# A change to a kernel

A Trainium2 kernel in raw Bass. Each change is traced through the code before it is run; then its result is given, and at the end why.

## The inputs

The reference program's inputs, by name, type and shape:

~~~text
x: float32 [16, 128, 256]
ctx_1024: float32 [16, 128, 256]
mask_Bx1xS2_ik1: int32 [16, 1, 128]
L0_ffn_in_proj_w: float32 [4, 768, 256]
L0_ffn_in_proj_b: float32 [4, 768]
L0_ffn_out_proj_w: float32 [4, 256, 256]
L0_ffn_out_proj_b: float32 [4, 256]
L0_ffn_ln1_w: float32 [4, 256]
L0_ffn_ln1_b: float32 [4, 256]
L0_ffn_lin1_w: float32 [4, 1024, 256]
L0_ffn_lin1_b: float32 [4, 1024]
L0_ffn_lin2_w: float32 [4, 256, 1024]
L0_ffn_lin2_b: float32 [4, 256]
L0_ffn_ln2_w: float32 [4, 256]
L0_ffn_ln2_b: float32 [4, 256]
L0_ffn_gate_w: float32 [4, 256]
L0_ffn_gate_b: float32 [4]
L1_xattn_Wq: float32 [256, 256]
L1_xattn_bq: float32 [256]
L1_xattn_Wk: float32 [256, 256]
L1_xattn_bk: float32 [256]
L1_xattn_Wv: float32 [256, 256]
L1_xattn_bv: float32 [256]
L1_xattn_Wo: float32 [256, 256]
L1_xattn_bo: float32 [256]
L1_ffn_index_b: int32 [512]
L1_ffn_index_t: int32 [512]
L1_ffn_sw1: float32 [128, 256]
L1_ffn_sb1: float32 [128]
L1_ffn_sw2: float32 [128, 256]
L1_ffn_sb2: float32 [128]
L1_ffn_sw3: float32 [256, 128]
L1_ffn_sb3: float32 [256]
L1_ffn_s_ln_g: float32 [128]
L1_ffn_s_ln_b: float32 [128]
L1_ffn_sg_w: float32 [1, 256]
L1_ffn_sg_b: float32 [1]
L1_ffn_eg_w: float32 [8, 256]
L1_ffn_eg_b: float32 [8]
L1_ffn_exp_bias: float32 [8]
L1_ffn_ew1: float32 [8, 128, 256]
L1_ffn_eb1: float32 [8, 128]
L1_ffn_ew2: float32 [8, 128, 256]
L1_ffn_eb2: float32 [8, 128]
L1_ffn_ew3: float32 [8, 256, 128]
L1_ffn_eb3: float32 [8, 256]
L1_ffn_sel_ln_g: float32 [128]
L1_ffn_sel_ln_b: float32 [128]
~~~

## The kernel

This version passes the check below. Parts that the changes do not touch are left out, as marked.

~~~python
import concourse.bass as bass
from concourse import mybir
from contextlib import ExitStack
B, S, D = 16, 128, 256
KC = D // 128
H, HD = 16, 16
E, TOPK = 4, 2
DFF = 1024
FC = DFF // 128
EM, HM, M = 8, 128, 512
MT = M // 128
UNITS = B * TOPK
# ... lines 13 to 19 left out
W_ALL = E * W_EXP
WCH = W_ALL // B
# ... lines 22 to 41 left out
def encoder_kernel(nc, x_d, ctx_d, mask_d, w_d, wc_d, vec_d, vc_d, b1_d, gw_d, gb_d, tw_d, tvec_d, tg_d, tb_d,
# ... lines 43 to 47 left out
    ds = bass.ds
    stack = ExitStack()
    with stack:
        def sb(name, shape, dt=f32):
            return stack.enter_context(nc.sbuf_tensor(name, shape, dt))
        ps = stack.enter_context(nc.psum_tensor("ps", [128, 8, 512], f32))
        x = sb("x", [128, B * D])
        w_hi = sb("w_hi", [128, W_ALL], bf16)
        w_lo = sb("w_lo", [128, W_ALL], bf16)
# ... lines 57 to 62 left out
        ones = sb("ones", [128, 128])
        gmean = sb("gmean", [128, KC, B])
# ... lines 65 to 84 left out
        ybo = sb("ybo", [128, 2, D])
        t1 = sb("t1", [128, D])
        ctxb = sb("ctxb", [128, 2, D])
        oT = ctxb[:, :, :].rearrange("p j (a q) -> p (j a) q", q=128)
        ctxc = sb("ctxc", [128, D])
        x1 = sb("x1", [128, D])
        x1b = sb("x1b", [128, D])
# ... lines 92 to 96 left out
        t2 = sb("t2", [128, D])
        y2 = sb("y2", [128, D])
# ... lines 99 to 103 left out
        stage = sb("stage", [128, 2, WCH])
        kraw = vec[:, 0:K_ALL]
        gl = h[:, 0:12 * B * E].rearrange("p (k j) -> p k j", j=B * E)
        gprod = h[:, 768:768 + KC * B * E].rearrange("p (c b e) -> p c b e", b=B, e=E)
        gs = h[:, 896:896 + 8 * B].rearrange("p (k b) -> p k b", b=B)
        wc_raw = pT[:, :, :].rearrange("p h q -> p (h q)")
        stage_b = stage[:, :, :].rearrange("p a w -> p (a w)").bitcast(bf16)
        wc_hi, wc_lo = stage_b[:, 0:W_CAUS], stage_b[:, W_CAUS:2 * W_CAUS]
        vc = stage[:, :, :].rearrange("p a w -> p (a w)")[:, W_CAUS:W_CAUS + 4 * D]
        tstage = vec[:, R_STAGE:R_STAGE + 2 * TCH].rearrange("p (a w) -> p a w", a=2)
        tvec = vec[:, R_TVEC:R_TVEC + U_ALL]
        acc, fin = x1b, x1
        comb = vec[:, R_COMB:R_COMB + MT * 3 * D]
        row_i = vec[:, R_ROWI:R_ROWI + 2 * M].rearrange("p (a m) -> p a m", a=2).bitcast(i32)
        row_f = vec[:, R_ROWF:R_ROWF + 2 * M].rearrange("p (a m) -> p a m", a=2)
        finD = vec[:, R_FIN:R_FIN + MT * D]
        pos = vec[:, R_POS:R_POS + M]
# ... lines 121 to 130 stand in the diff
        (a_stats, a_var, a_veps, a_rstd, a_q, a_T, a_hi, a_split, a_s, a_m01, a_neg, a_sm, a_sn, a_max, a_bias,
         a_p, a_pT, a_pTs, a_pv, a_rsum, a_keep, a_x, a_gstats, a_gvar, a_gveps, a_grstd, a_g, a_gm, a_gmean) = (
            sem("a_" + n) for n in ("stats", "var", "veps", "rstd", "q", "T", "hi", "split", "s", "m01", "neg", "sm",
                                    "sn", "max", "bias", "p", "pT", "pTs", "pv", "rsum", "keep", "x", "gstats", "gvar",
                                    "gveps", "grstd", "g", "gm", "gmean"))
        g_prod, g_log, g_fill, g_dve, g_exp, g_ready = (
            sem("g_" + n) for n in ("prod", "log", "fill", "dve", "exp", "ready"))
        (y_stats, y_var, y_veps, y_rstd, y_ready, yT_psum, yT_hi, yT_ready) = (
            sem("y_" + n) for n in ("stats", "var", "veps", "rstd", "ready", "T_psum", "T_hi", "T_ready"))
        (qk_psum, v_psum, qk_sb, v_sb, qkT_psum, qkT_hi, qk_split, s_psum, m_max, m_hi, m_split, mT_psum, mT_sb, st_psum,
         pT_a, pT_b, oT_psum, oT_sb, o_row, o_rsum, o_sb, oo_psum, oo_hi, oo_split, proj_psum, ybo_ready) = (
            sem(n) for n in ("qk_psum", "v_psum", "qk_sb", "v_sb", "qkT_psum", "qkT_hi", "qk_split", "s_psum", "m_max", "m_hi",
                             "m_split", "mT_psum", "mT_sb", "st_psum", "pT_a", "pT_b", "oT_psum", "oT_sb", "o_row",
                             "o_rsum", "o_sb", "oo_psum", "oo_hi", "oo_split", "proj_psum", "ybo_ready"))
# ... lines 145 to 152 left out
        c_ctx, tw_in0, tw_in1, tw_hi, tw_lo, s_comb, s_shared, s_out = (
            sem("c_" + n) for n in ("ctx", "tw_in0", "tw_in1", "tw_hi", "tw_lo", "comb", "shared", "out"))
# ... lines 155 to 161 left out
        d_yT, d_yhi, d_ysplit, d_gl, d_gb, d_ge, d_sel, d_diff, d_we, d_oT, d_oTs, d_bias, d_bias_sb, d_h = (
            a_T, a_hi, a_split, a_s, a_bias, a_p, a_max, a_keep, a_pTs, a_pT, a_m01, a_pv, a_neg, a_gm)
        d_hsel, d_e, d_var, d_veps, d_rstd, d_gn, d_gg, d_z, d_zT, d_zhi, d_zsplit, d_o, d_fin = (
            a_x, a_rsum, a_var, a_veps, a_rstd, a_q, a_g, a_sm, a_sn, a_gstats, a_gvar, a_grstd, a_gmean)
        d_y = a_gveps
# ... lines 167 to 172 left out
        gidx = sb("gidx", [128, MT], i32)
        sidx = sb("sidx", [128, MT], i32)
        dg = sb("dg", [128, 10, EM + 1])
        dsm = sb("dsm", [128, 8])
        ohT = ooh[0:EM, :, :].rearrange("p c k -> p (c k)").bitcast(f32)
        bsel = qk
        hsel = o
        de = y2
        ident = cst[:, C_ID:C_ID + 128]
        mask_eo = [cst[:, C_ME:C_ME + 1], cst[:, C_MO:C_MO + 1]]
        att = ps[:, 0:4, :].rearrange("p g (s k) -> p g s k", k=128)
        selb = kst[:, K_SEL:K_SEL + 512].rearrange("p (s k) -> p s k", k=128)
        causb = kst[:, K_CS:K_CS + 256].rearrange("p (s k) -> p s k", k=128)
        halves = cst[:, C_HALF:C_HALF + 1]
# ... lines 187 to 206 stand in the diff
                sp.dma_start(b1f[half], b1_d[:, 512 * half:512 * half + 512]).then_inc(b1_in, 16)
            sp.wait_ge(cst_ready, 1)
# ... lines 209 to 227 stand in the diff
            sp.wait_ge(yT_psum, B + 2)
            sp.dma_start(ctxc[:, :], ctx_d[:, 2 * D:3 * D]).then_inc(c_ctx, 16)
            sp.wait_ge(y2_ready, UNITS)
            sp.dma_start(tstage[:, 0, :], tw_d[:, 0:TCH]).then_inc(tw_in0, 16)
            sp.dma_start(tstage[:, 1, :], tw_d[:, TCH:2 * TCH]).then_inc(tw_in1, 16)
            sp.dma_start(tvec, tvec_d.broadcast_to([128, U_ALL])).then_inc(tvec_in, 16)
            sp.dma_start(tg[:, :, :], tg_d).then_inc(tg_in, 16)
            sp.dma_start(pos, pos_d.broadcast_to([128, M])).then_inc(idx_in, 16)
            sp.dma_start(idx_i[:, 0, :], ib_d).then_inc(idx_in, 16)
            sp.dma_start(idx_i[:, 1, :], it_d).then_inc(idx_in, 16)
            sp.dma_start(row_i[:, 0, :], ibr_d.broadcast_to([128, M])).then_inc(idx_in, 16)
            sp.dma_start(row_i[:, 1, :], itr_d.broadcast_to([128, M])).then_inc(idx_in, 16)
            def next_weights(c, j):
                sp.wait_ge(tw_lo, c - 1)
                sp.dma_start(tstage[:, j, :], tw_d[:, ds(c * TCH, TCH)]).then_inc(tw_in1 if j else tw_in0, 16)
            def next_context(b):
                sp.wait_ge(yT_psum, b + B)
                sp.dma_start(ctxc[:, :], ctx_d[:, ds(b * D, D)]).then_inc(c_ctx, 16)
            def put_tokens(b):
                sp.wait_ge(s_y, b + C1)
                sp.dma_start(comb_d[ds(b * S, S), 0:D], x[:, ds(b * D, D)]).then_inc(s_comb, 16)
                sp.dma_start(comb_d[ds(b * S, S), D:2 * D], t1[:, :]).then_inc(s_comb, 16)
            def put_shared(b):
                sp.wait_ge(s_sum, b + C1)
                sp.dma_start(comb_d[ds(b * S, S), 2 * D:3 * D], acc[:, :]).then_inc(s_shared, 16)
                sp.dma_start(out[ds(b * S, S), :], fin[:, :]).then_inc(s_out, 16)
# ... lines 254 to 259 left out
            with sp.Fori(1, B // 2 - 2) as j:
# ... lines 261 to 278 left out
            sp.wait_ge(s_out, 16 * B)
            sp.wait_ge(d_out, 16 * MT)
        @block.tensor
        def _(pe):
            mm = nc.tensor.matmul
            def transposed(src, bank, c0, n):
                for j in range(n):
                    last = nc.tensor.transpose(ps[:, bank, c0 + 128 * j:c0 + 128 * (j + 1)], src(j), ident)
                return last
            def split_products(dst, lhs_hi, lhs_lo, rhs_hi, rhs_lo, chunks, first=True, final=True):
                for j in range(chunks):
                    mm(dst, lhs_hi(j), rhs_hi(j), start=(first and j == 0), stop=False)
                    mm(dst, lhs_lo(j), rhs_hi(j), start=False, stop=False)
                    last = mm(dst, lhs_hi(j), rhs_lo(j), start=False, stop=(final and j == chunks - 1))
# ... lines 293 to 323 stand in the diff
                          start=(c == 0), stop=(c == KC - 1))
            last.then_inc(g_log, 1)
            def prep(k, with_ctx, bank=4):
                pe.wait_ge(y_ready, k + 1)
                last = transposed(lambda c: y[:, 128 * c:128 * c + 128], bank, 0, KC)
                if with_ctx:
                    pe.wait_ge(c_ctx, (k - (B - 1)) * 16)
                    last = transposed(lambda c: ctxc[:, 128 * c:128 * c + 128], bank, 256, KC)
                last.then_inc(yT_psum, 1)
            def w_of(base, wh, wl, off, stride, width):
                return (lambda c: wh[:, ds(base + off + c * stride, width)],
                        lambda c: wl[:, ds(base + off + c * stride, width)])
            def yT(src):
                return (lambda c: ycT_hi[:, src + c, :]), (lambda c: ycT_lo[:, src + c, :])
            PROJ_QKV, PROJ_CAUSAL = 12, 18
            def projection(n, k, base, i):
# ... lines 340 to 347 left out
                else:
# ... lines 349 to 351 left out
                    off, width, wh, wl = base + (W_QKV + kind * D + c * 3 * D), (D if kind == 2 else 2 * D), w_hi, w_lo
# ... lines 353 to 356 left out
                ins = mm(dst, lhs, rhs, start=(c == 0 and part == 0), stop=(c == KC - 1 and part == 2))
# ... lines 358 to 364 left out
            def scores(n, causal):
                pe.wait_ge(qkT_hi, n + 1)
                if causal:
                    for g in range(4):
                        mm(ps[:, g, :], identb[:, :], causb[:, 0:1, :].broadcast_to([128, 4, 128]),
                           start=True, stop=False)
                for c in range(KC):
                    for g in range(4):
                        r = slice(32 * g, 32 * g + 32)
                        last = mm(att[:, g, 2 * c:2 * c + 2, :], qh[r, c, :], khm[r, c, :, :],
                                  start=not causal, stop=(not causal or c == KC - 1))
                last.then_inc(s_psum, 1)
# ... lines 377 to 380 left out
            def scores_T(n, causal, beside=lambda slot: None):
                pe.wait_ge(qk_split, n + 1)
                pe.wait_ge(mT_sb, n + 1)
                if causal:
                    for g in range(4):
                        mm(ps[:, g, :], identb[:, :], causb[:, 1:2, :].broadcast_to([128, 4, 128]),
                           start=True, stop=False)
                for c in range(KC):
                    for s in range(2):
                        terms = ((khm, qh), (khm, ql), (klm, qh), (None, None))
                        for k, (kt, qt) in enumerate(terms):
                            for g in range(4):
# ... lines 393 to 396 left out
                                last = mm(att[:, g, 2 * c + s, :], lhs, rhs, start=(not causal and k == 0), stop=stop)
                            if 4 * (2 * c + s) + k == 15:
                                last.then_inc(st_psum, 1)
                            beside(4 * (2 * c + s) + k)
            def values(n, bank):
                pe.wait_ge(v_sb, n + 1)
                for g in range(4):
# ... lines 404 to 407 left out
                    for c in range(KC):
                        for s in range(2):
                            hd = head(g, c, s)
                            a, j = hd // 4, hd % 4
                            last = mm(ps[32 * j:32 * j + 32, bank, 128 * a:128 * a + 128], v[:, hd, :],
                                      pT[:, 4 * g + 2 * c + s, :], start=True, stop=True)
                last.then_inc(oT_psum, 1)
# ... lines 415 to 422 left out
            def out_proj(n, base):
                pe.wait_ge(oo_split, n + 1)
                w = w_of(0, wc_hi, wc_lo, W_OUT, D, D) if base is None else w_of(base, w_hi, w_lo, W_OUT, D, D)
                split_products(ps[:, 5, 0:D], lambda c: ooh[:, c, :], lambda c: ool[:, c, :], *w,
                               KC).then_inc(proj_psum, 1)
            def x1_transposes(n):
                pe.wait_ge(x1_ready, n + 1)
                transposed(lambda c: x1[:, 128 * c:128 * c + 128], 6, 0, KC).then_inc(x1T_psum, 1)
            def hidden(n, half, base, e):
# ... lines 432 to 438 left out
                mm(dst, kst[0:64, ds(e * 128 + K_ROW, 128)], b1hl[:, 512 * half:512 * half + 512],
                   start=True, stop=False)
                for c in range(KC):
                    mm(dst, xh[:, c, :], w(w_hi, c), start=False, stop=False)
                    mm(dst, xh[:, c, :], w(w_lo, c), start=False, stop=False)
                if half == 0:
                    pe.wait_ge(x1T_split, n + 1)
                for c in range(KC):
                    last = mm(dst, xl[:, c, :], w(w_hi, c), start=False, stop=(c == KC - 1))
                last.then_inc(h_b if half else h_a, 1)
# ... lines 449 to 452 left out
            def second(n, j0, j1, base):
# ... lines 454 to 457 left out
                last = split_products(ps[:, 7, 0:D], lambda j: hh[:, j0 + j, :], lambda j: hl[:, j0 + j, :],
                                      lambda j: w_hi[:, ds(base + (W_L2 + (j0 + j) * D), D)],
                                      lambda j: w_lo[:, ds(base + (W_L2 + (j0 + j) * D), D)],
                                      j1 - j0, first=(j0 == 0), final=(j1 == FC))
                if j1 == FC:
                    last.then_inc(ff_psum, 1)
# ... lines 464 to 512 left out
            pe.wait_ge(w_lo_ready, B)
            pe.wait_ge(w_hi_ready, B)
# ... lines 515 to 536 left out
            with pe.Fori(1, B - 1) as b:
# ... lines 538 to 547 left out
            def sh_transposes(f):
                pe.wait_ge(s_y, f + C1)
                transposed(lambda c: t1[:, 128 * c:128 * c + 128], 7, 0, KC).then_inc(s_yT, 1)
            def sh_hidden(f):
                pe.wait_ge(s_ysplit, f + C1)
                split_products(ps[:, 7, 256:256 + 2 * HM], lambda c: xh[:, c, :], lambda c: xl[:, c, :],
                               *w_of(0, w_hi, w_lo, T_S12, 2 * HM, 2 * HM), KC).then_inc(s_h, 1)
# ... lines 555 to 557 left out
            def sh_out(g):
                pe.wait_ge(s_zsplit, g + C1)
                split_products(ps[:, 6, 0:D], lambda c: hh[:, 0, :], lambda c: hl[:, 0, :],
                               *w_of(0, w_hi, w_lo, T_S3, D, D), 1).then_inc(s_o, 1)
# ... lines 562 to 604 left out
            with pe.Fori(2, B - 2) as b:
# ... lines 606 to 614 left out
            with pe.Fori(0, MT) as t:
# ... lines 616 to 620 left out
                for q in range(4):
                    last = split_products(ps[:, q, :], lambda c: xh[:, c, :], lambda c: xl[:, c, :],
                                          lambda c: w_hi[:, T_E12 + c * 2048 + 512 * q:T_E12 + c * 2048 + 512 * q + 512],
                                          lambda c: w_lo[:, T_E12 + c * 2048 + 512 * q:T_E12 + c * 2048 + 512 * q + 512], KC)
                last.then_inc(d_h, 1)
# ... lines 626 to 628 left out
                mm(ps[:, 7, :], ohT, tb, start=True, stop=True).then_inc(d_bias, 1)
# ... lines 630 to 632 left out
                for q in range(4):
                    last = split_products(ps[:, q, :], lambda c: hh[:, 0, :], lambda c: hl[:, 0, :],
                                          lambda c: w_hi[:, T_E3 + 512 * q:T_E3 + 512 * q + 512],
                                          lambda c: w_lo[:, T_E3 + 512 * q:T_E3 + 512 * q + 512], 1)
                last.then_inc(d_o, 1)
        @block.scalar
        def _(act):
            A = nc.scalar.activation
            def copy(dst, src):
                return nc.scalar.copy(dst, src)
            act.wait_ge(cst_in, 16)
            copy(identb[:, :], ident)
            act.wait_ge(kst_in, 16)
            copy(kst[:, :], kraw).then_inc(cst_ready, 1)
            act.wait_ge(b1_zero, 1)
            act.wait_ge(b1_in, 32)
            copy(b1hl[0:E, 0:512], b1f[0])
            copy(b1hl[0:E, 512:1024], b1f[1]).then_inc(b1_hi, 1)
            with act.Fori(0, B // 2) as i:
                n = [i * 2 + (j + 1) for j in range(2)]
                for j in range(2):
                    act.wait_ge(a_T, n[j])
                    copy(yca_hi[j][:, 0:4, :], ps[:, 4 * j, :].rearrange("p (c k) -> p c k", k=128)).then_inc(a_hi, 1)
                act.wait_ge(w_in0, i * 16 + 16)
                copy(w_hi[:, ds(i * (2 * WCH), WCH)], stage[:, 0, :]).then_inc(w_hi_ready, 1)
                for j in range(2):
                    act.wait_ge(a_bias, n[j])
                    A(ta[j][:, 0:128], ta[j][:, 128:256], ACT.Exp, bias=mx[:, 8 * j + 1:8 * j + 2], scale=SCALE_A,
# ... lines 661 to 664 left out
                act.wait_ge(w_in1, i * 16 + 16)
                copy(w_hi[:, ds(i * (2 * WCH) + WCH, WCH)], stage[:, 1, :]).then_inc(w_hi_ready, 1)
            act.wait_ge(wc_in, 16)
            act.wait_ge(w_lo_ready, B)
# ... lines 669 to 674 left out
            def qk_hi(n):
# ... lines 676 to 678 left out
                for s in range(2):
                    last = A(khm[:, :, s, :], kk, ACT.Copy, scale=mask_eo[s])
                last.then_inc(qkT_hi, 1)
# ... lines 682 to 729 left out
            with act.Fori(1, B - 1) as b:
# ... lines 731 to 735 left out
            def tw(c, turn, j):
                act.wait_ge(tw_in1 if j else tw_in0, turn * 16)
                copy(w_hi[:, ds(c * TCH, TCH)], tstage[:, j, :]).then_inc(tw_hi, 1)
# ... lines 739 to 771 left out
            with act.Fori(1, B // 2 - 1) as i:
# ... lines 773 to 781 left out
            with act.Fori(0, MT) as t:
# ... lines 783 to 798 left out
        def _(dve):
            tt, ts, stt, cp = (nc.vector.tensor_tensor, nc.vector.tensor_scalar, nc.vector.scalar_tensor_tensor,
                               nc.vector.tensor_copy)
            def stats(src, i, n, done_stats, done_var):
                nc.vector.memset(junk[:, 0:1], 0.0)
                nc.vector.bn_stats(st[:, i, :], src).then_inc(done_stats, 1)
                dve.wait_ge(done_stats, n + 1)
                nc.vector.memset(junk[:, 1:2], 0.0)
                nc.vector.bn_aggr(mv[:, i, :], st[:, i, :]).then_inc(done_var, 1)
            def normalized(dst, src, i):
                return ts(dst, src, mv[:, i, 0:1], rs[:, i, :], ALU.subtract, ALU.mult)
            nc.vector.memset(ones[:, :], 1.0).then_inc(ones_ready, 1)
            nc.vector.memset(b1hl[:, :], 0.0).then_inc(b1_zero, 1)
            dve.wait_ge(b1_hi, 1)
            for half in range(2):
                tt(b1hl[32:32 + E, 512 * half:512 * half + 512], b1f[half], b1hl[0:E, 512 * half:512 * half + 512],
                   ALU.subtract).then_inc(b1_ready, 1)
            dve.wait_ge(b1_ready, 2)
            nc.vector.memset(v[:, :, :], 0.0).then_inc(vones_ready, 1)
            dve.wait_ge(vones_ready, 1)
# ... lines 819 to 843 stand in the diff
                    tt(tb2[j][:, 0:S], ps[:, 4 * j + 1, 0:S], h[:, 256 * j:256 * j + S], ALU.mult).then_inc(a_sm, 1)
                for j in range(2):
                    dve.wait_ge(a_sm, n[j])
                    tt(ta[j][:, 128:256], tb2[j][:, 0:S], h[:, 256 * j + S:256 * j + 2 * S], ALU.add).then_inc(a_sn, 1)
                for j in range(2):
                    dve.wait_ge(a_sn, n[j])
                    nc.vector.tensor_reduce(mx[:, 8 * j:8 * j + 1], ta[j][:, 128:256], AX.X, ALU.max).then_inc(a_max, 1)
# ... lines 851 to 862 stand in the diff
                    stt(xb[j], ps[:, 4 * j + 3, 0:D], mx[:, 8 * j + 4:8 * j + 5], xb[j], ALU.mult, ALU.add).then_inc(a_x, 1)
# ... lines 864 to 876 stand in the diff
                ins.then_inc(g_dve, 1)
                dve.wait_ge(g_dve, count[0])
            dve.wait_ge(gw_in, 32)
            dve.wait_ge(a_gmean, B)
            for c in range(KC):
                last = tt(gprod[:, c, :, :], gmean[:, c, :].rearrange("p (b o) -> p b o", o=1).broadcast_to([128, B, E]),
                          gw[:, c:c + 1, :].broadcast_to([128, B, E]), ALU.mult)
            last.then_inc(g_prod, 1)
            dve.wait_ge(g_log, 1)
            def be(k):
                return gl[:, k, :].rearrange("p (b e) -> p b e", e=E)
            def per_b(k):
                return gs[:, k, :].rearrange("p (b o) -> p b o", o=1).broadcast_to([128, B, E])
            def const_e(c0):
# ... lines 891 to 895 left out
            g_link(tt(be(1), be(0), per_b(0), ALU.subtract))
            g_link(tt(be(3), be(0), per_b(0), ALU.is_equal))
            g_link(tt(be(4), be(3), const_e(C_RNK4), ALU.mult))
            g_link(nc.vector.tensor_reduce(gs[:, 1, :], be(4), AX.X, ALU.max))
            g_link(tt(be(5), be(4), per_b(1), ALU.is_equal))
            g_link(ts(be(6), be(5), -3.0e38, None, ALU.mult))
            g_link(ts(be(7), be(5), -1.0, 1.0, ALU.mult, ALU.add))
            g_link(tt(be(8), be(0), be(7), ALU.mult))
# ... lines 904 to 906 left out
            g_link(tt(be(4), be(3), const_e(C_RNK4), ALU.mult))
# ... lines 908 to 912 left out
            g_link(tt(be(10), be(2), per_b(5), ALU.mult))
            slots = gate_w[:, :].rearrange("p (b s) -> p b s", s=TOPK)
            picks = chosen[:, :].rearrange("p (b s) -> p b s", s=TOPK)
            for s, k in ((0, 5), (1, 9)):
                g_link(tt(be(11), be(10), be(k), ALU.mult))
                g_link(nc.vector.tensor_reduce(slots[:, :, s], be(11), AX.X, ALU.add))
                g_link(tt(be(11), be(k), const_e(C_ID4), ALU.mult))
                g_link(nc.vector.tensor_reduce(gs[:, 6 + s, :], be(11), AX.X, ALU.add))
                g_link(cp(picks[:, :, s], gs[:, 6 + s, :]))
            dve.wait_ge(vec_in, 16 * E)
            nc.vector.memset(dsm[:, 7:8], 0.0).then_inc(g_ready, 1)
            def y_stats_of(xb, k):
                stats(xb, 0, k, y_stats, y_var)
            def y_of(xb, k, uses=None):
# ... lines 927 to 929 left out
                normalized(y[:, :], xb, 0).then_inc(y_ready, 1)
            def y_low(k, n, bank=4):
                dve.wait_ge(yT_hi, k + 1)
                tt(ycT_lo[:, 0:n, :], ps[:, bank, 0:128 * n].rearrange("p (c k) -> p c k", k=128), ycT_hi[:, 0:n, :],
                   ALU.subtract).then_inc(yT_ready, 1)
# ... lines 935 to 943 left out
            def qk_low(n):
                dve.wait_ge(qkT_hi, n + 1)
                tt(ql[:, :, :], ps[:, 4, 0:D].rearrange("p (c k) -> p c k", k=128), qh[:, :, :], ALU.subtract)
                kk = ps[:, 4, D:2 * D].rearrange("p (c k) -> p c k", k=128)
                for s in range(2):
                    last = stt(klm[:, :, s, :], kk, mask_eo[s], khm[:, :, s, :], ALU.mult, ALU.subtract)
                last.then_inc(qk_split, 1)
            def maxima(n):
# ... lines 952 to 958 left out
                tt(mtile[:, :, 1, :], many, mtile[:, :, 0, :], ALU.subtract).then_inc(m_split, 1)
            def o_norm(n, bank=1):
# ... lines 961 to 964 left out
                tt(o[:, :].rearrange("p (h d) -> p h d", d=HD), rows[:, :, 0:HD],
                   o_rs[:, :].rearrange("p (h o) -> p h o", o=1).broadcast_to([128, H, HD]), ALU.mult).then_inc(o_sb, 1)
            def o_low(n):
                dve.wait_ge(oo_hi, n + 1)
                tt(ool[:, :, :], ps[:, 5, D:2 * D].rearrange("p (c k) -> p c k", k=128), ooh[:, :, :],
                   ALU.subtract).then_inc(oo_split, 1)
            def sum1(n, slot):
                dve.wait_ge(proj_psum, n + 1)
                dve.wait_ge(ybo_ready, n + 1)
                tt(t1[:, :], ps[:, 5, 0:D], ybo[:, slot, :], ALU.add).then_inc(res1, 1)
                dve.wait_ge(res1, n + 1)
                stats(t1[:, :], 1, n, l1_stats, l1_var)
            def norm1(n):
# ... lines 978 to 980 left out
                normalized(x1[:, :], t1[:, :], 1).then_inc(l1_xn, 1)
            def x1_low(n):
                dve.wait_ge(x1T_hi, n + 1)
                tt(xl[:, :, :], ps[:, 6, 0:D].rearrange("p (c k) -> p c k", k=128), xh[:, :, :],
                   ALU.subtract).then_inc(x1T_split, 1)
            def h_low(n, half):
                dve.wait_ge(hh_b if half else hh_a, n + 1)
                tt(hl[:, 4 * half:4 * half + 4, :], ps[:, 7 - half, :].rearrange("p (c k) -> p c k", k=128),
                   hh[:, 4 * half:4 * half + 4, :], ALU.subtract).then_inc(hl_b if half else hl_a, 1)
            def sum2(n):
                dve.wait_ge(ff_psum, n + 1)
                dve.wait_ge(x1b_ready, n + 1)
                tt(t2[:, :], ps[:, 7, 0:D], x1b[:, :], ALU.add).then_inc(res2, 1)
                dve.wait_ge(res2, n + 1)
                stats(t2[:, :], 2, n, l2_stats, l2_var)
            def norm2(n):
                dve.wait_ge(l2_rstd, n + 1)
                normalized(y2[:, :], t2[:, :], 2).then_inc(l2_xn, 1)
            def add_expert(n, xb):
                dve.wait_ge(y2_ready, n + 1)
                stt(xb, y2[:, :], gate_w[:, ds(n, 1)], xb, ALU.mult, ALU.add).then_inc(x_acc, 1)
# ... lines 1002 to 1037 left out
            def x3(n, b):
                dve.wait_ge(proj_psum, n + 1)
                dve.wait_ge(ybo_ready, n + 1)
                tt(at(b), ps[:, 5, 0:D], ybo[:, 0, :], ALU.add).then_inc(res1, 1)
                dve.wait_ge(res1, n + 1)
                stats(at(b), 1, n, s_stats, s_var)
            def sh_y(b):
# ... lines 1045 to 1047 left out
                normalized(t1[:, :], at(b), 1).then_inc(s_y, 1)
            def sh_low(f):
                dve.wait_ge(s_yhi, f + C1)
                tt(xl[:, :, :], ps[:, 7, 0:D].rearrange("p (c k) -> p c k", k=128), xh[:, :, :],
                   ALU.subtract).then_inc(s_ysplit, 1)
# ... lines 1053 to 1055 left out
            def sh_gated(f):
                dve.wait_ge(s_e, f + C1)
                ts(de[:, HM:2 * HM], de[:, 0:HM], 1.0, None, ALU.add).then_inc(s_e1, 1)
# ... lines 1059 to 1061 left out
                tt(h[:, 2 * HM:3 * HM], h[:, 0:HM], de[:, 0:HM], ALU.mult).then_inc(s_a, 1)
                dve.wait_ge(s_a, f + C1)
                tt(h[:, 3 * HM:4 * HM], h[:, 2 * HM:3 * HM], h[:, HM:2 * HM], ALU.mult).then_inc(s_g, 1)
                dve.wait_ge(s_g, f + C1)
                stats(h[:, 3 * HM:4 * HM], 2, f + UNITS, s_gst, s_gvar)
            def sh_gnorm(f):
                dve.wait_ge(s_grs, f + C1)
                normalized(h[:, 2 * HM:3 * HM], h[:, 3 * HM:4 * HM], 2).then_inc(s_gn, 1)
            def sh_zlow(g):
                dve.wait_ge(s_zhi, g + C1)
                tt(hl[:, 0, :], ps[:, 6, 256:256 + HM], hh[:, 0, :], ALU.subtract).then_inc(s_zsplit, 1)
# ... lines 1073 to 1124 left out
            with dve.Fori(1, B - 1) as b:
                block(b * 2, 0, b * 2 + 1, (b - 1) * 2 + 1, ((b - 1) * 2, at(b - 1)), b + 1, at(b + 1))
                block(b * 2 + 1, 1, b * 2 + 2, b * 2, ((b - 1) * 2 + 1, at(b - 1)), None, None)
            dve.wait_ge(vc_in, 16)
# ... lines 1129 to 1135 left out
            with dve.Fori(2, B - 2) as b:
# ... lines 1137 to 1146 left out
            def rows_of(src_b, src_t, fb, ft, tmp, flat, key):
                for src, f, size in ((src_b, fb, B), (src_t, ft, S)):
                    i_link(cp(f, src))
                    i_link(ts(tmp, f, 0.0, float(size), ALU.is_lt, ALU.mult))
                    i_link(tt(f, f, tmp, ALU.add))
                i_link(ts(tmp, fb, 0.0, None, ALU.is_lt))
                i_link(ts(flat, fb, float(B - 1), None, ALU.is_gt))
                i_link(tt(tmp, tmp, flat, ALU.add))
                i_link(ts(flat, ft, 0.0, None, ALU.is_lt))
                i_link(tt(tmp, tmp, flat, ALU.add))
                i_link(ts(flat, ft, float(S - 1), None, ALU.is_gt))
                i_link(tt(tmp, tmp, flat, ALU.add))
                i_link(ts(key, tmp, float(4 * B * S), None, ALU.mult))
                i_link(ts(fb, fb, 0.0, float(B - 1), ALU.max, ALU.min))
                i_link(ts(ft, ft, 0.0, float(S - 1), ALU.max, ALU.min))
                i_link(ts(fb, fb, float(S), None, ALU.mult))
# ... lines 1163 to 1169 left out
            for t in range(MT):
                i_link(stt(h[:, 0:M], pT[:, 0:4, :].rearrange("p h q -> p (h q)"), ids[:, 4, t:t + 1], pos, ALU.is_equal,
                           ALU.mult))
                i_link(nc.vector.tensor_reduce(ids[:, 5, t:t + 1], h[:, 0:M], AX.X, ALU.max))
            i_link(tt(ids[:, 6, :], ids[:, 5, :], cst[:, C_M:C_M + MT], ALU.is_gt))
            i_link(ts(ids[:, 7, :], ids[:, 6, :], float(4 * B * S), None, ALU.mult))
# ... lines 1176 to 1179 left out
            tt(tg_l[:, :, :], tg[:, :, :], tg_h[:, :, :], ALU.subtract).then_inc(tg_split, 1)
            CHAIN = 3 + 4 + 2 + 3 + (EM - 1) + 5 + EM + 2
            with dve.Fori(0, MT) as t:
# ... lines 1183 to 1188 left out
                tt(xl[:, :, :], ps[:, 4, 0:D].rearrange("p (c k) -> p c k", k=128), xh[:, :, :],
                   ALU.subtract).then_inc(d_ysplit, 1)
# ... lines 1191 to 1193 left out
                link(ts(dg[:, 2, :], dg[:, 1, :], 1.0, None, ALU.add))
# ... lines 1195 to 1197 left out
                link(ts(dg[:, 5, 0:EM], dg[:, 4, 0:EM], dsm[:, 0:1], None, ALU.is_equal))
                link(tt(dg[:, 6, 0:EM], dg[:, 5, 0:EM], cst[:, C_RNK8:C_RNK8 + EM], ALU.mult))
                link(nc.vector.tensor_reduce(dsm[:, 1:2], dg[:, 6, 0:EM], AX.X, ALU.max))
                ts(dg[:, 7, 0:EM], dg[:, 6, 0:EM], dsm[:, 1:2], None, ALU.is_equal).then_inc(d_sel, 1)
                dve.wait_ge(d_sel, t + D1)
                link(tt(dg[:, 8, 0:EM], dg[:, 7, 0:EM], dg[:, 3, 1:EM + 1], ALU.mult))
                link(nc.vector.tensor_reduce(dsm[:, 2:3], dg[:, 8, 0:EM], AX.X, ALU.add))
                tt(dsm[:, 3:4], dg[:, 3, 0:1], dsm[:, 2:3], ALU.subtract).then_inc(d_diff, 1)
                dve.wait_ge(d_we, t + D1)
                link(ts(dsm[:, 5:6], dsm[:, 4:5], 1.0, None, ALU.add))
                link(nc.vector.reciprocal(dsm[:, 4:5], dsm[:, 5:6]))
                link(ts(dsm[:, 5:6], dsm[:, 4:5], -1.0, 1.0, ALU.mult, ALU.add))
                dve.wait_ge(d_bias_sb, t + D1)
                dve.wait_ge(d_h, t + D1)
                for e in range(EM):
                    src = bsel[:, 0:2 * HM] if e == 0 else hsel[:, :]
                    ins = stt(hsel[:, :], ps[:, e // 2, 256 * (e % 2):256 * (e % 2) + 256], dg[:, 7, e:e + 1], src,
                              ALU.mult, ALU.add)
# ... lines 1216 to 1219 left out
                link(ts(de[:, HM:2 * HM], de[:, 0:HM], 1.0, None, ALU.add))
                link(nc.vector.reciprocal(de[:, 0:HM], de[:, HM:2 * HM]))
                link(tt(h[:, 0:HM], hsel[:, 0:HM], de[:, 0:HM], ALU.mult))
                link(tt(h[:, HM:2 * HM], h[:, 0:HM], hsel[:, HM:2 * HM], ALU.mult))
# ... lines 1224 to 1227 left out
                normalized(h[:, 2 * HM:3 * HM], h[:, HM:2 * HM], 2).then_inc(d_gn, 1)
                dve.wait_ge(d_zhi, t + D1)
                tt(hl[:, 0, :], ps[:, 6, 0:HM], hh[:, 0, :], ALU.subtract).then_inc(d_zsplit, 1)
                dve.wait_ge(d_o, t + D1)
                for e in range(EM):
                    src = bsel[:, 2 * HM:] if e == 0 else acc[:, :]
                    link(stt(acc[:, :], ps[:, e // 2, 256 * (e % 2):256 * (e % 2) + 256], dg[:, 7, e:e + 1], src,
                             ALU.mult, ALU.add))
                link(ts(acc[:, :], acc[:, :], dsm[:, 5:6], None, ALU.mult))
                link(stt(acc[:, :], comb[:, ds(t * (3 * D) + 2 * D, D)], dsm[:, 4:5], acc[:, :], ALU.mult, ALU.add))
                tt(finD[:, ds(t * D, D)], acc[:, :], comb[:, ds(t * (3 * D), D)], ALU.add).then_inc(d_fin, 1)
                assert step[0] == CHAIN, step[0]
        @block.gpsimd
        def _(pool):
            tt = nc.gpsimd.tensor_tensor
            def rstd(i, n, var, veps, done):
                pool.wait_ge(var, n)
                tt(rs[:, i, :], mv[:, i, 1:2], cst[:, C_EPS:C_EPS + 1], ALU.add).then_inc(veps, 1)
# ... lines 1246 to 1263 stand in the diff
                return pool.value_load(chosen[0:1, ds(u, 1)], min_val=0, max_val=E - 1)
            def at(b):
                return x[:, ds(b * D, D)]
            def y_bias(u, k, slot, base):
                if not isinstance(u, int) or u > 0:
                    pool.wait_ge(res1, (k - 1) * 2 + (slot + 1) if not isinstance(k, int) else 2 * k + slot - 1)
                pool.wait_ge(y_ready, k + 1)
                tt(ybo[:, slot, :], y[:, :], vec[:, ds(base + V_OUT, D)], ALU.add).then_inc(ybo_ready, 1)
            def affine1(n, base):
                rstd(1, n + 1, l1_var, l1_veps, l1_rstd)
                pool.wait_ge(l1_xn, n + 1)
                tt(x1[:, :], x1[:, :], vec[:, ds(base + V_G1, D)], ALU.mult).then_inc(l1_g, 1)
                pool.wait_ge(l1_g, n + 1)
                tt(x1[:, :], x1[:, :], vec[:, ds(base + V_B1, D)], ALU.add).then_inc(x1_ready, 1)
            def x1_bias(n, base):
                pool.wait_ge(x1_ready, n + 1)
                tt(x1b[:, :], x1[:, :], vec[:, ds(base + V_L2, D)], ALU.add).then_inc(x1b_ready, 1)
            def affine2(n, base):
                pool.wait_ge(l2_xn, n + 1)
                tt(y2[:, :], y2[:, :], vec[:, ds(base + V_G2, D)], ALU.mult).then_inc(l2_g, 1)
                pool.wait_ge(l2_g, n + 1)
                tt(y2[:, :], y2[:, :], vec[:, ds(base + V_B2, D)], ALU.add).then_inc(y2_ready, 1)
            def y_root(k):
                rstd(0, k + 1, y_var, y_veps, y_rstd)
            def block(n, f, bn, bf, next_k):
# ... lines 1289 to 1291 left out
                if f is not None:
                    rstd(2, f + 1, l2_var, l2_veps, l2_rstd)
# ... lines 1294 to 1303 left out
            with pool.Fori(1, B - 1) as b:
# ... lines 1305 to 1317 left out
            def x_bias(b):
                pool.wait_ge(res1, b + UNITS)
                tt(ybo[:, 0, :], at(b), vc[:, V_OUT:V_OUT + D], ALU.add).then_inc(ybo_ready, 1)
            pool.wait_ge(vc_in, 16)
            x_bias(0)
            y_root(B + 2)
            rstd(1, C1, s_var, s_veps, s_rstd)
            rstd(2, UNITS, l2_var, l2_veps, l2_rstd)
            affine2(UNITS - 1, bs[2])
            def tw(c, j):
                pool.wait_ge(tw_hi, c + 1)
                tt(w_lo[:, ds(c * TCH, TCH)], tstage[:, j, :], w_hi[:, ds(c * TCH, TCH)], ALU.subtract).then_inc(tw_lo, 1)
            def sh_affine(f):
                pool.wait_ge(s_gn, f + C1)
                tt(h[:, 512:512 + HM], h[:, 2 * HM:3 * HM], tvec[:, U_SG:U_SG + HM], ALU.mult).then_inc(s_gg, 1)
# ... lines 1333 to 1339 left out
            def block_c(b, parts, weights):
# ... lines 1341 to 1346 left out
                if "sh1" in parts:
                    rstd(2, b + (C1 - 1), s_gvar, s_gveps, s_grs)
                if "att" in parts:
                    rstd(1, b + C1, s_var, s_veps, s_rstd)
# ... lines 1351 to 1356 left out
            with pool.Fori(1, B // 2 - 1) as i:
# ... lines 1358 to 1370 left out
            with pool.Fori(0, MT) as t:
                rstd(2, t + D1, d_var, d_veps, d_rstd)
                pool.wait_ge(d_gn, t + D1)
                tt(h[:, 512:512 + HM], h[:, 2 * HM:3 * HM], tvec[:, U_EG:U_EG + HM], ALU.mult).then_inc(d_gg, 1)
# ... lines 1375 to 1378 left out
            for t in range(MT):
                pool.wait_ge(d_fin, t + D1)
                nc.gpsimd.indirect_dma_start(out=out[:, :],
                                             out_offset=bass.IndirectOffsetOnAxis(ap=sidx[:, t:t + 1], axis=0),
                                             in_=finD[:, t * D:(t + 1) * D], in_offset=None,
                                             bounds_check=B * S - 1, oob_is_err=False).then_inc(d_out, 16)
# ... lines 1385 to 1407 left out
def kernel(**inputs):
# ... lines 1409 to 1415 left out
    tokens = lambda t: np.ascontiguousarray(t.transpose(1, 0, 2).reshape(S, B * D))
# ... lines 1417 to 1431 left out
    arrays = {
        "x": tokens(a["x"]), "ctx": tokens(a["ctx_1024"]), "mask": a["mask_Bx1xS2_ik1"].reshape(1, B * S),
# ... lines 1434 to 1442 left out
    out = nc.dram_tensor("out", (B * S, D), mybir.dt.float32, kind="ExternalOutput").ap()
    comb = nc.dram_tensor("comb", (B * S, 3 * D), mybir.dt.float32, kind="Internal").ap()
    encoder_kernel(nc, *args, out, comb)
    r = run_bass_kernel_spmd(nc, [arrays], core_ids=[0])
    return np.asarray(r.results[0]["out"]).reshape(B, S, D)
~~~

## The check

Each version is built for the chip and then run in the instruction-level simulator with its race detector on. The run must end, and the outputs must be finite and agree with the reference within bounds. A version can fail by a data race, a semaphore race, a deadlock, NaN or inf, wrong values, a read of memory that it has not written, or a refusal by the build. The simulator fills memory that was never written with NaN and refuses most reads of bytes that still belong to an earlier tile. The race detector takes semaphore waits and drains, with what follows from them, as order. Queue order serves between TensorE's matmuls and transposes, except in the row-tile case below; on another engine it does not order a compute instruction's write after an earlier compute instruction's read, whatever the distance. It also counts as data races, when nothing orders them, two engines on one PSUM bank and 32-partition quadrant, reads included; two matmuls from different row tiles of one tiling mode into one bank and quadrant; and two Pool instructions in which different Q7 cores both read or both write the same 16 partitions, the cores being counted from each operand's start partition. A wait on an engine's compute instruction covers its earlier compute instructions. Most reads of SBUF or PSUM bytes last written under another tensor's name are refused, padding included.

## Change 1, to the kernel above

~~~diff
--- before.py
+++ after.py
@@ -121,10 +121,11 @@
         idx_i = sb("idx_i", [128, 2, MT], i32)
         def sem(name):
             return stack.enter_context(nc.semaphore(name))
-        (x_in0, x_in1, ctx_in0, ctx_in1, cst_in, kst_in, mask_in, w_in0, w_in1, vec_in, b1_in, gw_in, wc_in, vc_in,
+        (x_in0, x_in1, ctx_in00, ctx_in01, ctx_in10, ctx_in11, cst_in, kst_in, mask_in, w_in0, w_in1, vec_in, b1_in, gw_in, wc_in, vc_in,
          tvec_in) = (sem(n) for n in (
-             "x_in0", "x_in1", "ctx_in0", "ctx_in1", "cst_in", "kst_in", "mask_in", "w_in0", "w_in1", "vec_in", "b1_in",
+             "x_in0", "x_in1", "ctx_in00", "ctx_in01", "ctx_in10", "ctx_in11", "cst_in", "kst_in", "mask_in", "w_in0", "w_in1", "vec_in", "b1_in",
              "gw_in", "wc_in", "vc_in", "tvec_in"))
+        ctx_in = ((ctx_in00, ctx_in01), (ctx_in10, ctx_in11))
         cst_ready, ones_ready, vones_ready, b1_zero, b1_hi, b1_ready, w_hi_ready, w_lo_ready, wc_hi_ready, wc_ready = (
             sem(n) for n in ("cst_ready", "ones_ready", "vones_ready", "b1_zero", "b1_hi", "b1_ready", "w_hi_ready",
                              "w_lo_ready", "wc_hi_ready", "wc_ready"))
@@ -187,20 +188,24 @@
         def head(g, c, s):
             return 8 * c + 2 * g + s
         b1f = [v[0:E, :, :].rearrange("p h k -> p (h k)"), qk[0:E, :]]
-        ya, ta, tb2 = (y, y2), (t1, o), (t2, ybo[:, 0, :])
+        ya, ta, tb2, tg2 = (y, y2), (t1, o), (t2, ybo[:, 0, :]), (x1, x1b)
+        ctx_a = ((ctxb[:, 0, :], ctxb[:, 1, :]), (ctxc[:, :], ybo[:, 1, :]))
+        PAIRS = B // 2
         yca_hi, yca_lo = (ycT_hi, hh), (ycT_lo, hl)
         block = stack.enter_context(nc.Block())
         @block.sync
         def _(sp):
             sp.dma_start(x[:, 0:2 * D], x_d[:, 0:2 * D]).then_inc(x_in0, 16)
             sp.dma_start(cst[:, :], cst_d).then_inc(cst_in, 16)
-            sp.dma_start(ctxb[:, 0, :], ctx_d[:, 0:D]).then_inc(ctx_in0, 16)
-            sp.dma_start(ctxb[:, 1, :], ctx_d[:, D:2 * D]).then_inc(ctx_in1, 16)
+            sp.dma_start(ctx_a[0][0], ctx_d[:, 0:D]).then_inc(ctx_in[0][0], 16)
+            sp.dma_start(ctx_a[0][1], ctx_d[:, D:2 * D]).then_inc(ctx_in[0][1], 16)
             sp.dma_start(kraw, kst_d).then_inc(kst_in, 16)
             sp.dma_start(mask_i, mask_d.broadcast_to([128, B * S])).then_inc(mask_in, 16)
             sp.dma_start(stage[:, 0, :], w_d[:, 0:WCH]).then_inc(w_in0, 16)
             sp.dma_start(stage[:, 1, :], w_d[:, WCH:2 * WCH]).then_inc(w_in1, 16)
             sp.dma_start(x[:, 2 * D:], x_d[:, 2 * D:]).then_inc(x_in1, 16)
+            sp.dma_start(ctx_a[1][0], ctx_d[:, 2 * D:3 * D]).then_inc(ctx_in[1][0], 16)
+            sp.dma_start(ctx_a[1][1], ctx_d[:, 3 * D:4 * D]).then_inc(ctx_in[1][1], 16)
             sp.dma_start(gw[:, :, :], gw_d).then_inc(gw_in, 16)
             sp.dma_start(gate_b[:, :], gb_d.broadcast_to([128, E])).then_inc(gw_in, 16)
             for half in range(2):
@@ -209,19 +214,24 @@
             for e in range(E):
                 sp.dma_start(vec[:, e * V_EXP:(e + 1) * V_EXP],
                              vec_d[:, e * V_EXP:(e + 1) * V_EXP].broadcast_to([128, V_EXP])).then_inc(vec_in, 16)
-            with sp.Fori(0, B // 2 - 1) as i:
+            def next_of_pair(i, parity, with_ctx):
                 for j in range(2):
                     sp.wait_ge(w_lo_ready, i * 2 + (j + 1))
                     sp.dma_start(stage[:, j, :], w_d[:, ds(i * (2 * WCH) + (2 + j) * WCH, WCH)]).then_inc(
                         w_in1 if j else w_in0, 16)
-                for j in range(2):
-                    sp.wait_ge(a_x, i * 2 + (j + 1))
-                    sp.dma_start(ctxb[:, j, :], ctx_d[:, ds(i * (2 * D) + (2 + j) * D, D)]).then_inc(
-                        ctx_in1 if j else ctx_in0, 16)
+                    if with_ctx:
+                        sp.wait_ge(a_x, i * 2 + (j + 1))
+                        sp.dma_start(ctx_a[parity][j], ctx_d[:, ds(i * (2 * D) + (4 + j) * D, D)]).then_inc(
+                            ctx_in[parity][j], 16)
+            with sp.Fori(0, PAIRS // 2 - 1) as p:
+                next_of_pair(p * 2, 0, True)
+                next_of_pair(p * 2 + 1, 1, True)
+            next_of_pair(PAIRS - 2, 0, False)
             sp.wait_ge(a_neg, B)
             sp.dma_start(wc_raw, wc_d).then_inc(wc_in, 16)
             sp.wait_ge(w_lo_ready, B)
             sp.dma_start(vc, vc_d.broadcast_to([128, 4 * D])).then_inc(vc_in, 16)
+            sp.wait_ge(a_x, B)
             sp.dma_start(ctxc[:, :], ctx_d[:, 0:D]).then_inc(c_ctx, 16)
             sp.wait_ge(yT_psum, B + 1)
             sp.dma_start(ctxc[:, :], ctx_d[:, D:2 * D]).then_inc(c_ctx, 16)
@@ -293,31 +303,43 @@
                 return last
             pe.wait_ge(cst_ready, 1)
             pe.wait_ge(ones_ready, 1)
-            with pe.Fori(0, B // 2) as i:
+            def gate_means(i):
+                for j in range(2):
+                    pe.wait_ge(a_g, i * 2 + (j + 1))
+                    for c in range(KC):
+                        last = mm(ps[:, 4 * j + 3, c:c + 1], tg2[j][:, 128 * c:128 * c + 128], ones[:, 0:1],
+                                  start=True, stop=True)
+                    last.then_inc(a_gm, 1)
+            def pair(i, parity, gate, turn):
                 n = [i * 2 + (j + 1) for j in range(2)]
+                ctx = ctx_a[parity]
                 for j in range(2):
                     pe.wait_ge(a_q, n[j])
-                    pe.wait_ge(ctx_in1 if j else ctx_in0, i * 16 + 16)
+                    pe.wait_ge(ctx_in[parity][j], turn * 16)
                     transposed(lambda c: ya[j][:, 128 * c:128 * c + 128], 4 * j, 0, KC)
-                    transposed(lambda c: ctxb[:, j, 128 * c:128 * c + 128], 4 * j, 256, KC).then_inc(a_T, 1)
+                    transposed(lambda c: ctx[j][:, 128 * c:128 * c + 128], 4 * j, 256, KC).then_inc(a_T, 1)
                 for j in range(2):
                     pe.wait_ge(a_split, n[j])
                     split_products(ps[:, 4 * j + 1, 0:128], lambda c: yca_hi[j][:, c, :], lambda c: yca_lo[j][:, c, :],
                                    lambda c: yca_hi[j][:, KC + c, :], lambda c: yca_lo[j][:, KC + c, :],
                                    KC).then_inc(a_s, 1)
+                if gate is not None:
+                    gate_means(gate)
                 for j in range(2):
                     pe.wait_ge(a_p, n[j])
                     transposed(lambda c: ta[j][:, 0:128], 4 * j + 2, 0, 1).then_inc(a_pT, 1)
                 for j in range(2):
                     pe.wait_ge(a_pTs, n[j])
-                    mm(ps[:, 4 * j + 3, 0:D], h[:, 512 + 128 * j:640 + 128 * j], ctxb[:, j, :],
+                    if gate is not None:
+                        pe.wait_ge(a_gmean, gate * 2 + (j + 1))
+                    mm(ps[:, 4 * j + 3, 0:D], h[:, 512 + 128 * j:640 + 128 * j], ctx[j],
                        start=True, stop=True).then_inc(a_pv, 1)
-                for j in range(2):
-                    pe.wait_ge(a_g, n[j])
-                    for c in range(KC):
-                        last = mm(ps[:, 4 * j + 2, c:c + 1], tb2[j][:, 128 * c:128 * c + 128], ones[:, 0:1],
-                                  start=True, stop=True)
-                    last.then_inc(a_gm, 1)
+            pair(0, 0, None, 1)
+            with pe.Fori(0, PAIRS // 2 - 1) as p:
+                pair(p * 2 + 1, 1, p * 2, p + 1)
+                pair(p * 2 + 2, 0, p * 2 + 1, p + 2)
+            pair(PAIRS - 1, 1, PAIRS - 2, PAIRS // 2)
+            gate_means(PAIRS - 1)
             pe.wait_ge(g_prod, 1)
             for c in range(KC):
                 last = mm(ps[:, 5, 0:B * E], ones[:, :], gprod[:, c, :, :].rearrange("p b e -> p (b e)"),
@@ -819,25 +841,39 @@
             nc.vector.memset(v[:, :, HD:HD + 1], 1.0).then_inc(vones_ready, 1)
             dve.wait_ge(mask_in, 16)
             dve.wait_ge(x_in0, 16)
-            dve.wait_ge(x_in1, 16)
-            with dve.Fori(0, B // 2) as i:
-                n = [i * 2 + (j + 1) for j in range(2)]
-                xb = [x[:, ds(i * (2 * D) + j * D, D)] for j in range(2)]
-                for j in range(2):
-                    stats(xb[j], j, i * 2 + j, a_stats, a_var)
+            def tokens_of(i):
+                return [x[:, ds(i * (2 * D) + j * D, D)] for j in range(2)]
+            def pair_stats(i):
+                for j in range(2):
+                    stats(tokens_of(i)[j], j, i * 2 + j, a_stats, a_var)
+            def pair_tokens(i):
+                for j in range(2):
+                    dve.wait_ge(a_rstd, i * 2 + (j + 1))
+                    normalized(ya[j][:, :], tokens_of(i)[j], j).then_inc(a_q, 1)
                 for j in range(2):
                     m01, neg = h[:, 256 * j:256 * j + S], h[:, 256 * j + S:256 * j + 2 * S]
                     mi = mask_i[:, ds(i * (2 * S) + j * S, S)]
                     ts(m01, mi, 0.0, None, ALU.not_equal).then_inc(a_m01, 1)
-                    dve.wait_ge(a_m01, n[j])
+                    dve.wait_ge(a_m01, i * 2 + (j + 1))
                     ts(neg, m01, 1.0, -NEG / SCALE_A, ALU.subtract, ALU.mult).then_inc(a_neg, 1)
-                for j in range(2):
-                    dve.wait_ge(a_rstd, n[j])
-                    normalized(ya[j][:, :], xb[j], j).then_inc(a_q, 1)
+            def gate_tokens(i):
+                for j in range(2):
+                    dve.wait_ge(a_grstd, i * 2 + (j + 1))
+                    normalized(tg2[j][:, :], tokens_of(i)[j], 2 + j).then_inc(a_g, 1)
+            def gate_means(i):
+                for j in range(2):
+                    dve.wait_ge(a_gm, i * 2 + (j + 1))
+                    ts(gmean[:, :, ds(i * 2 + j, 1)], ps[:, 4 * j + 3, 0:KC].rearrange("p (c o) -> p c o", o=1), 1.0 / S,
+                       None, ALU.mult).then_inc(a_gmean, 1)
+            def pair(i, gate, following):
+                n = [i * 2 + (j + 1) for j in range(2)]
+                xb = tokens_of(i)
                 for j in range(2):
                     dve.wait_ge(a_hi, n[j])
                     tt(yca_lo[j][:, 0:4, :], ps[:, 4 * j, :].rearrange("p (c k) -> p c k", k=128),
                        yca_hi[j][:, 0:4, :], ALU.subtract).then_inc(a_split, 1)
+                if gate is not None:
+                    gate_tokens(gate)
                 for j in range(2):
                     dve.wait_ge(a_s, n[j])
                     dve.wait_ge(a_neg, n[j])
@@ -851,12 +887,18 @@
                 for j in range(2):
                     dve.wait_ge(a_max, n[j])
                     ts(mx[:, 8 * j + 1:8 * j + 2], mx[:, 8 * j:8 * j + 1], -SCALE_A, None, ALU.mult).then_inc(a_bias, 1)
+                if following is not None:
+                    pair_stats(following)
+                if gate is not None:
+                    gate_means(gate)
                 for j in range(2):
                     dve.wait_ge(a_p, n[j])
                     nc.vector.reciprocal(mx[:, 8 * j + 3:8 * j + 4], mx[:, 8 * j + 2:8 * j + 3]).then_inc(a_rsum, 1)
                 for j in range(2):
                     dve.wait_ge(a_rsum, n[j])
                     ts(mx[:, 8 * j + 4:8 * j + 5], mx[:, 8 * j + 3:8 * j + 4], KEEP, None, ALU.mult).then_inc(a_keep, 1)
+                if following is not None:
+                    pair_tokens(following)
                 for j in range(2):
                     dve.wait_ge(a_keep, n[j])
                     dve.wait_ge(a_pv, n[j])
@@ -864,13 +906,15 @@
                 for j in range(2):
                     dve.wait_ge(a_x, n[j])
                     stats(xb[j], 2 + j, i * 2 + j, a_gstats, a_gvar)
-                for j in range(2):
-                    dve.wait_ge(a_grstd, n[j])
-                    normalized(tb2[j][:, :], xb[j], 2 + j).then_inc(a_g, 1)
-                for j in range(2):
-                    dve.wait_ge(a_gm, n[j])
-                    ts(gmean[:, :, ds(i * 2 + j, 1)], ps[:, 4 * j + 2, 0:KC].rearrange("p (c o) -> p c o", o=1), 1.0 / S,
-                       None, ALU.mult).then_inc(a_gmean, 1)
+            pair_stats(0)
+            pair_tokens(0)
+            dve.wait_ge(x_in1, 16)
+            pair(0, None, 1)
+            with dve.Fori(1, PAIRS - 1) as i:
+                pair(i, i - 1, i + 1)
+            pair(PAIRS - 1, PAIRS - 2, None)
+            gate_tokens(PAIRS - 1)
+            gate_means(PAIRS - 1)
             count = [0]
             def g_link(ins):
                 count[0] += 1
@@ -1246,18 +1290,29 @@
                 pool.wait_ge(veps, n)
                 tt(rs[:, i, :], rs[:, i, :], halves, ALU.pow).then_inc(done, 1)
             pool.wait_ge(cst_in, 16)
-            with pool.Fori(0, B // 2) as i:
-                n = [i * 2 + (j + 1) for j in range(2)]
-                for j in range(2):
-                    rstd(j, n[j], a_var, a_veps, a_rstd)
-                pool.wait_ge(w_hi_ready, n[0])
-                tt(w_lo[:, ds(i * (2 * WCH), WCH)], stage[:, 0, :], w_hi[:, ds(i * (2 * WCH), WCH)],
+            def pair_roots(i):
+                for j in range(2):
+                    rstd(j, i * 2 + (j + 1), a_var, a_veps, a_rstd)
+            def gate_roots(i):
+                for j in range(2):
+                    rstd(2 + j, i * 2 + (j + 1), a_gvar, a_gveps, a_grstd)
+            def weights_low(i, j):
+                pool.wait_ge(w_hi_ready, i * 2 + (j + 1))
+                tt(w_lo[:, ds(i * (2 * WCH) + j * WCH, WCH)], stage[:, j, :], w_hi[:, ds(i * (2 * WCH) + j * WCH, WCH)],
                    ALU.subtract).then_inc(w_lo_ready, 1)
-                for j in range(2):
-                    rstd(2 + j, n[j], a_gvar, a_gveps, a_grstd)
-                pool.wait_ge(w_hi_ready, n[1])
-                tt(w_lo[:, ds(i * (2 * WCH) + WCH, WCH)], stage[:, 1, :], w_hi[:, ds(i * (2 * WCH) + WCH, WCH)],
-                   ALU.subtract).then_inc(w_lo_ready, 1)
+            pair_roots(0)
+            weights_low(0, 0)
+            pair_roots(1)
+            weights_low(0, 1)
+            with pool.Fori(1, PAIRS - 1) as i:
+                gate_roots(i - 1)
+                weights_low(i, 0)
+                pair_roots(i + 1)
+                weights_low(i, 1)
+            gate_roots(PAIRS - 2)
+            weights_low(PAIRS - 1, 0)
+            weights_low(PAIRS - 1, 1)
+            gate_roots(PAIRS - 1)
             pool.wait_ge(wc_hi_ready, 1)
             tt(wc_lo, wc_raw, wc_hi, ALU.subtract).then_inc(wc_ready, 1)
             def expert(u):
~~~

### Trace

1. Hunks in order.
 - Semaphores: `ctx_in0/1` become four `ctx_in[parity][j]`.
 - Views: `tg2 = (x1, x1b)`; `ctx_a` holds ctxb 0/1, then ctxc and `ybo[:, 1, :]`; `PAIRS` = 8.
 - SP: two extra context loads, `next_of_pair`, and `a_x >= B` before the ctxc reuse.
 - PE: gate means go one pair late, from bank 4j+2 to 4j+3; the context source alternates.
 - DVE: the stats and tokens of pair i+1 move into pair i, gate work of pair i-1 does too, and `x_in1` is awaited later.
 - Pool: roots and weight remainders are reordered.

2. Context trips. SP's p = 0, 1, 2 gives i = 0..5, loading offset `i*(2*D) + (4+j)*D`, which is contexts of pairs 2..7. The tail `next_of_pair(PAIRS - 2, 0, False)` loads weights only, for pair 7. PE runs pair 0 with turn 1, pairs 1 and 2 with turns 1 and 2 (p=0), pairs 5 and 6 with turns 3 and 4 (p=2), and pair 7 with turn 4. Each semaphore takes four loads of 16, so 64 is the last value and it is reached. Can a reload of `ctx_a[parity][j]` overtake the PV matmul? SP waits on `a_x` for pair i, token j. DVE issues that `stt` after `dve.wait_ge(a_pv, n[j])`, which covers PE's earlier transposes too. One load per semaphore is in flight at a time.

3. Does ctxc or ybo slot 1 meet another user? `tb2[1]` is `ybo[:, 0, :]`, the other half. The later ctxc load now follows `sp.wait_ge(a_x, B)`, after pair 7's PV. Pool's `y_bias` writes ybo after `y_ready`, a DVE increment after all `a_x` work. Both views keep their tensor names, and every read follows a `ctx_in` wait.

4. The removed `x_in1` wait. `pair_stats(0)` and `pair_tokens(0)` read x[:, 0:512], the `x_in0` load. `pair(0, None, 1)` reads x[:, 512:1024] through `pair_stats(1)`, after `dve.wait_ge(x_in1, 16)`. Nothing reads early.

5. DVE's early stats: may `pair_stats(i+1)` overwrite `mv[:, j]` and `st[:, j]` under earlier reads? `normalized` of pair i read mv and rs, then raised `a_q`. PE waits on it, raises `a_T`, ACT raises `a_hi`, and DVE has waited `a_hi` for both j. `bn_aggr`'s read of st is behind `a_var`, then Pool, then the `a_rstd` wait. Pool's read of mv precedes `a_rstd`. Pool's write of rs waits for the new `a_var`, which covers DVE's earlier `normalized`. For i=0 the count waited is 3 and 4; for the last `following` = 7 it is 15 and 16.

6. DVE's early tokens. `ya[j]` is rewritten in pair i after both `a_hi` waits, so PE's transposes have finished. m01 was last read by the `a_sm` multiply and neg by the `a_sn` add; DVE waited on both semaphores for both j before `pair_tokens(following)`. `a_m01` and `a_neg` run 1..16 as before. `a_neg >= B` now comes in pair 6, but it still follows every m01 read of the mask, and SP has pair 6's weight work ahead of it. Whether the mask shares bytes with `wc_raw` stands in left-out lines; the wait covers those reads either way.

7. Gate buffers. `gate_tokens(i-1)` reads mv/rs slots 2+j after `a_grstd`; x of pair i-1 was covered by an `a_x` wait. At the end of pair i the stats rewrite slots 2+j: is `gate_tokens` ordered before them? It raises `a_g`, PE's `gate_means` waits for it and raises `a_gm`, and DVE's `gate_means` waits for that before the reciprocals. The same chain frees x1 and x1b for the next trip, since PE's reads are behind `a_gm`. After the loop `gate_tokens(7)` and `gate_means(7)` close it before phase B uses x1 or slot 2.

8. Bank 4j+3. PE's gate matmul for pair i-1 follows `a_g`, a DVE increment later than the `stt` that read PV of pair i-1 and later than its `a_x` wait. DVE then reads columns 0:2 after `a_gm`. PE's PV into that bank waits `a_gmean, gate * 2 + (j + 1)`: for pair 1 counts 1 and 2, for pair 7 counts 13 and 14. With j=0 evacuated from bank 3, PE may be on bank 7, a different bank. Pair 0 has no gate and needs no wait. Column 0's group is complete before column 1's `start=True` clears bits, and the Trainium skill's PSUM page says only bits are cleared, not data. The final `gate_means(7)` waits `a_g` = 15 and 16, past pair 7's PV reads. Bank 4j+2 now carries only pT, whose rewrite follows PE's earlier `a_pTs` wait.

9. Other PE and ACT overwrites. Transposes of pair i+1 into bank 4j come after PE waited `a_split` of pair i, behind both readers. Scores into 4j+1 wait the next `a_split`, later on DVE than the `a_sm` reads. `yca_lo` is rewritten after DVE's `a_s` wait of the previous pair; `yca_hi` after `a_T`, which covers the earlier score matmuls. ACT's accumulator in mx[8j+2] follows the new `a_bias`, past the old reciprocal. `tb2` is now read only by the `a_sn` add.

10. Is there a cycle? In pair i, DVE needs `a_grstd(i-1)`. Pool reaches `gate_roots(i-1)` after `weights_low(i-1, 1)`, which needs ACT's second copy of trip i-1. SP feeds that stage after `w_lo_ready` of pair i-2 and `a_x(i-2, 0)`: all older. DVE then needs `a_rstd(i+1)`. Pool is behind `weights_low(i, 0)`, ACT's copy after `a_hi(i)`, and its load needs only `w_lo(i-1, 0)` and SP's finished trip i-2. Pool's `pair_roots(i+1)` needs `a_var` from DVE's `pair_stats`, issued before DVE waits. PE's gate step needs `a_g`, issued before DVE waits `a_s`, and PE has raised `a_s` before the gate step. PV's `a_gmean` precedes DVE's wait on `a_pv`. At the start Pool's `pair_roots(1)` waits for pair 0's mid-body, which needs only `a_rstd` of pair 0. ACT's left-out lines 661 to 664 are not known; nothing in their printed neighbours adds an edge forward.

11. Pool counts: pair roots 0, 1, then i+1 = 2..7; weights 0..7 in order, so `w_lo_ready` reaches 16 in the order SP expects; gate roots 0..5, 6, 7. The phase D aliases of the a_ semaphores keep B increments each. Operands stay SBUF on Pool, and matmul shapes are unchanged.

12. Space: no new tensor. Two more semaphores are taken; the Trainium skill gives 256 per core, and the total cannot be formed because some declarations are left out. That, with register pressure from nested index expressions, is a residual build risk without a printed fault.

13. Weighing: no race, cycle or wrong index follows from the printed lines. The riskiest new access is PV over the gate's bank 4j+3, closed by `pe.wait_ge(a_gmean, gate * 2 + (j + 1))`; next is the ctxc reuse, closed by `sp.wait_ge(a_x, B)`. The forecast is that the version passes.

Verdict before the run: it passes the check (chance of passing: 80 in 100).

### Result

The version passed the check.

## Why change 1 passed

A near version failed with a data race:

~~~text
RaceCondition: Single-core race (core 0)
WRITE(ctxc) without proper synchronization with prior op READ(ctxc) which is PE instruction #219, but this WRITE is only synchronized with PE instructions through #218. The current op is SDMA packets on HWDGE queue of SP (qSPDynamicHW) engines 0,1,2,3,4,5,6,7,8,9,10,11,12,13,14,15 (#47 on engine 0).
Prior Instruction I-556 :  PE Matmult wait:S[a_gmean]>=13 out=[dt.float32@ps_set+1536:[[4096, 128], [1, 256]]] in=[dt.float32@ctxc_set:[[256, 128], [1, 256]], dt.float32@h_set+512:[[1024, 128], [1, 128]]] start_tensor_calc=True stop_tensor_calc=True tile_size=(128, 128) tile_position=(0, 0)  update:S[a_pv]++1
[cut]
~~~

From that version to this one:

~~~diff
--- before.py
+++ after.py
@@ -232,4 +232,5 @@
             sp.wait_ge(w_lo_ready, B)
             sp.dma_start(vc, vc_d.broadcast_to([128, 4 * D])).then_inc(vc_in, 16)
+            sp.wait_ge(a_x, B)
             sp.dma_start(ctxc[:, :], ctx_d[:, 0:D]).then_inc(c_ctx, 16)
             sp.wait_ge(yT_psum, B + 1)
~~~

The place where the near version breaks is `ctxc`. The change makes it the parity 1 context buffer, `ctx_a = ((ctxb[:, 0, :], ctxb[:, 1, :]), (ctxc[:, :], ybo[:, 1, :]))`, so pair 7's matmul `mm(ps[:, 4 * j + 3, 0:D], ..., ctx[j], ...)` reads it just before the next phase's first load overwrites it. Before the change no matmul of this phase read `ctxc`, so that load needed no such wait.

`sp.wait_ge(a_x, B)` keeps it right. The sixteenth `a_x` comes from DVE's `stt` after `dve.wait_ge(a_pv, n[j])`, so both of pair 7's value matmuls are complete by then.

The near version lacks only that line. Its message names the DMA's write of `ctxc` against PE #219, a matmul reading `ctxc` and waiting `a_gmean>=13`. With `gate * 2 + (j + 1)` that is gate 6, j = 0: pair 7. `a_neg` and `w_lo_ready` at B ordered the DMA only through #218, likely the transpose that raises the last `a_pT`, reached through ACT lines left out.

The deciding rule comes from the check and the message: a write must be ordered after another engine's earlier read of the same bytes by waits or drains, with what follows from them. The Trainium skill's DMA page adds that the issuing sequencer waits before dispatch. The simulator's pass settles nothing about the chip.

The trace in hindsight. The forecast was right. Step 3 decided it, with "The later ctxc load now follows `sp.wait_ge(a_x, B)`, after pair 7's PV"; step 13 ranks this second, behind bank 4j+3, and the near version's run shows that without this line the check fails; no run shown tests the other wait. Recounted: four loads of 16 per context semaphore give 64; pair 7 waits `a_gmean` 13 and 14, and the message prints 13; the last early roots are 15 and 16; the semaphores grow by two. Step 9's accumulator in `mx`, step 6's mask overlap, step 10's ACT order and step 11's phase D counts rest partly on left-out lines. The pass settles step 12's doubt about the build and step 10's about a cycle, for this simulator.

To carry over. When a change lends a later phase's buffer to an earlier phase, find the first write of the later phase and check that a wait before it covers the last read of the earlier one, since waits on other work of that phase may stop one instruction short.
